# A change to a kernel

A Trainium2 kernel in raw Bass. Each change is traced through the code before it is run; then its result is given, and at the end why.

## The inputs

From the reference program:

~~~python
kernel_name = 'mk_xattn_ffn_d1_seqx_r4_aa7a8a'
~~~

The reference program's inputs, by name, type and shape:

~~~text
x: float32 [4, 512, 512]
ctx_2048: float32 [4, 512, 512]
L0_xattn_ln_w: float32 [512]
L0_xattn_ln_b: float32 [512]
L0_xattn_wq: float32 [2048, 512]
L0_xattn_wq_scale: float32 []
L0_xattn_q_in_scale: float32 [512]
L0_xattn_wqx: float32 [2048, 512]
L0_xattn_wqx_scale: float32 []
L0_xattn_qx_in_scale: float32 [512]
L0_xattn_wk: float32 [1024, 512]
L0_xattn_wk_scale: float32 []
L0_xattn_k_in_scale: float32 [512]
L0_xattn_wv: float32 [1024, 512]
L0_xattn_wv_scale: float32 []
L0_xattn_v_in_scale: float32 [512]
L0_xattn_w_kv_x: float32 [2048, 512]
L0_xattn_qln_w: float32 [128]
L0_xattn_qln_b: float32 [128]
L0_xattn_kln_w: float32 [128]
L0_xattn_kln_b: float32 [128]
L0_xattn_qxln_w: float32 [128]
L0_xattn_qxln_b: float32 [128]
L0_xattn_kxln_w: float32 [128]
L0_xattn_kxln_b: float32 [128]
L0_xattn_wproj: float32 [512, 4096]
L0_xattn_proj_w_scale: float32 []
L0_xattn_proj_in_scale: float32 []
L0_xattn_proj_smooth: float32 [4096]
L0_ffn_wq_gate: int32 [1408, 512]
L0_ffn_s_gate: float32 [1408]
L0_ffn_wq_up: int32 [1408, 512]
L0_ffn_s_up: float32 [1408]
L0_ffn_wq_down: int32 [512, 1408]
L0_ffn_s_down: float32 [512]
~~~

## The kernel

This version passes the check below. Parts that the changes do not touch are left out, as marked.

~~~python
from contextlib import ExitStack
import numpy as np
import concourse.bass as bass
from concourse import mybir
F32 = mybir.dt.float32
BF16 = mybir.dt.bfloat16
I16 = mybir.dt.int16
I32 = mybir.dt.int32
ALU = mybir.AluOpType
ACT = mybir.ActivationFunctionType
AX_X = mybir.AxisListType.X
P = 128
B, T, DM = 4, 512, 512
NTOK = B * T
G, D = 8, 128
HPG = 2
NH = G * HPG
CH = DM // P
TT = T // P
HID = 1408
HC = HID // P
SETS = 4
GW = 8 * D
STAGE_SIZE = 4 * DM
HEADS = 2 * HPG
UNITS = HEADS * TT
TILES = 2 * TT
EPS = 1e-5
FP8_MAX = 448.0
EXPONENT = 0x7F80
MIN_BINADE = 2.0 ** -6
KEEP4 = 24.0
FREE = 1
W_FREE = 2
Z_FREE = 2 * 2
COLS = {}
# ... lines 37 to 40 left out
NCOLS = sum(n for _, n in COLS.values())
def block_kernel(nc, x, ctx_t, w_group, w_proj, w_gate, w_up, w_down, cols, s_down, out):
# ... lines 43 to 46 left out
    heads_dram = nc.dram_tensor("quantised_heads", (B, G, P, HEADS * T), BF16, kind="Internal").ap()
    stack = ExitStack()
    with stack:
        def sb(name, shape, dt):
            return stack.enter_context(nc.sbuf_tensor(name, shape, dt))
        def psum(name):
            return stack.enter_context(nc.psum_tensor(name, [P, 512], F32))
        def sem(name):
            return stack.enter_context(nc.semaphore(name))
        wide = sb("wide", [P, 65536], BF16)
        local = sb("local", [P, 35840], BF16)
        w_raw = sb("w_raw", [P, 2 * GW], F32)
        ident = sb("ident", [P, P], F32)
        col = sb("col", [P, NCOLS], F32)
        wscale = sb("wscale", [P, CH * 8], F32)
        rsmooth = sb("rsmooth", [P, NH * 2], F32)
        qscaled = sb("qscaled", [P, 4], F32)
        pscale = sb("pscale", [P, 1], F32)
        centre = sb("centre", [P, 8], F32)
        minus_half = sb("minus_half", [P, 8], F32)
        stats = sb("stats", [P, TT, 6], F32)
        moments = sb("moments", [P, TT, 2], F32)
        spread = sb("spread", [P, TT], F32)
        rstd = sb("rstd", [P, TT], F32)
        w_sum = sb("w_sum", [P, 8], F32)
        w_mean = sb("w_mean", [P, 8], F32)
        neg_max = sb("neg_max", [P, 4], F32)
        p_sum = sb("p_sum", [P, 4], F32)
        r_sum = sb("r_sum", [P, 4], F32)
        sq_sum = sb("sq_sum", [P, 2, 4], F32)
        head_var = sb("head_var", [P, 2, 4], F32)
        head_rstd = sb("head_rstd", [P, 2, 4], F32)
        class Carve:
            def __init__(self, region):
                self.region, self.at = region, 0
            def __call__(self, shape, dt):
                n = int(np.prod(shape)) * (2 if dt in (F32, I32) else 1)
                v = self.region[:, self.at:self.at + n]
# ... lines 85 to 92 left out
        def c_(name, i=0, n=1):
            at = COLS[name][0] + i
            return col[:, at:at + n]
        carve = Carve(wide)
        xq = carve([SETS, CH, NTOK], BF16)
        ctx_hi = carve([CH, NTOK], BF16)
        ctx_lo = carve([CH, NTOK], BF16)
        PART, PAR = CH * GW, 2 * CH * GW
        w_bf = carve([2 * PAR], BF16)
        carve = Carve(wide)
# ... lines 103 to 106 left out
        carve.at = 2 * CH * NTOK + SETS * CH * NTOK + PAR - G * HEADS * DM
        wp = carve([G * HEADS, DM], BF16)
        stage = carve([2, STAGE_SIZE], F32)
        carve = Carve(stage.rearrange("p a b -> p (a b)").bitcast(BF16))
# ... lines 111 to 113 left out
        carve = Carve(local)
        x_in = carve([2, TT, DM], F32)
        z1 = carve([TT, DM], F32)
        z2 = carve([TT, DM], F32)
        y4 = carve([2, SETS * T], BF16)
        mag4 = carve([SETS * T], BF16)
        sum4 = carve([SETS * T], BF16)
        ctx_raw = carve([NTOK], F32)
        rscale = carve([SETS * CH], F32)
        ln_scale = carve([SETS * CH], F32)
        ln_bias = carve([SETS * CH], F32)
        carve = Carve(local)
        qk_hi = carve([2, 2, 3, T], BF16)
        qk_lo = carve([2, 2, 3, T], BF16)
# ... lines 128 to 131 left out
        heads = carve([HEADS, T], BF16)
        y = carve([2, T], BF16)
        mag = carve([T], BF16)
        summed = carve([T], BF16)
        sq = carve([3 * D], F32)
        qn = carve([2, 3 * D], F32)
        qk_full = carve([3 * D], F32)
        p_exp = carve([2, T], F32)
        p_norm = carve([2, T], F32)
        carve = Carve(local)
        x1 = carve([2 * TT * DM], F32)
        z3 = carve([TT, DM], F32)
# ... lines 144 to 150 left out
        ps_pt = [psum(f"ps_pt{i}") for i in range(2)]
# ... lines 152 to 155 left out
        EARLY_BANKS = [*ps_pj, ps_qt]
        def raw(c):
            return w_raw[:, bass.ds((c % 2) * GW, GW)]
        waited_act = sem("waited_act")
        waited_dve = sem("waited_dve")
        cols_in = sem("cols_in")
# ... lines 162 to 166 left out
        ctx_loaded = sem("ctx_loaded")
        ctx_hi_done = sem("ctx_hi_done")
        ctx_lo_done = sem("ctx_lo_done")
        ln_step = sem("ln_step")
        ln_var = sem("ln_var")
        ln_rstd = sem("ln_rstd")
        ln_z = sem("ln_z")
        zt_done = sem("zt_done")
        y4_done = sem("y4_done")
        quant_step = sem("quant_step")
        xq_done = sem("xq_done")
        w_loaded = sem("w_loaded")
        w_step = sem("w_step")
        w_centred = sem("w_centred")
# ... lines 181 to 204 left out
        heads_done = sem("heads_done")
# ... lines 206 to 227 left out
        LN_STEPS = 2 * TT
        QUANT_STEPS = 4
        EARLY_ROW = G * HEADS - PAR // DM
        EARLY_PIECES = (G * HEADS - EARLY_ROW) // (GW // DM)
        ROWS = STAGE_SIZE // DM
        PROJ_PIECES = EARLY_ROW // ROWS
        N_STAGE = PROJ_PIECES + 2 * CH + -(-HC // ROWS)
        SLOTS = B * UNITS
        GROUP_TILES = B * TILES
        GROUP_HEADS = B * HEADS
        MAX_LAG, EXP_LAG, SUM_LAG, NORM_LAG = 1, 1, 2, 2
        TURN_LAG, HI_LAG, LO_LAG = 3, 4, 4
        PV_LAG, Y_LAG, QUANT_LAG, STORE_LAG = 6, 9, 10, 11
        SQ_LAG, VAR_LAG, QN_LAG = 1, 1, 2
        QT_LAG, QK_LAG, REST_LAG = 5, 6, 6
        PREP_FIRST, PREP_STEP = 4, 10
        SUMS_LAG, CENTRE_LAG, SCALE_LAG, W_HI_LAG, W_LO_LAG = 2, 2, 3, 4, 5
        TAIL = 4 + STORE_LAG
        EARLY_SLOTS = [2 + 5 * n for n in range(EARLY_PIECES)]
        CONVERT_LAG = 3
        STAGE_SLOTS = [SLOTS - UNITS + 2 + 2 * n for n in range(PROJ_PIECES)]
        STAGE_SLOTS += [SLOTS + CONVERT_LAG + n for n in range(TAIL - CONVERT_LAG - 3)]
        CONVERT_SLOTS = [slot + CONVERT_LAG for slot in STAGE_SLOTS]
        HEADS_SLOT = STORE_LAG + SLOTS - UNITS
        EARLY_TILES, EARLY_FIRST = 3, SLOTS + 3
        EARLY_STEP = -(-EARLY_TILES * G * HEADS // (SLOTS + TAIL - EARLY_FIRST))
        def slots(last):
            return range(SLOTS + (TAIL if last else 0))
        def unit_at(slot, lag, first):
            u = slot - lag
            return [u] if u < SLOTS and (u >= 0 or not first) else []
        def head_at(slot, lag, first):
            u = slot - lag - (TT - 1)
            return [u // TT] if u % TT == 0 and u < SLOTS and (u >= 0 or not first) else []
        def tile_at(slot, lag, first, last):
            k, odd = divmod(slot - lag - 1, 2)
            n = GROUP_TILES - TILES if last else GROUP_TILES
            return [k] if not odd and k < n and (k >= 0 or not first) else []
        def prep_at(slot, lag, last):
            return [c for c in range(CH) if PREP_FIRST + PREP_STEP * c + lag == slot and not last]
        def tile_place(k):
            return (k // TILES + 1) % 2, k % TILES
        def stage_pieces(wp_d, wg_d, wu_d, wd_d):
            pieces = []
            v = wp_d.rearrange("(f p) n -> p f n", p=P)
            for r in range(0, EARLY_ROW, ROWS):
                pieces.append((v[:, r:r + ROWS], wp[:, r:r + ROWS], 0.0))
            for k, src in enumerate((wg_d, wu_d)):
                v = src.rearrange("(c p) n -> p c n", p=P)
                for c in range(CH):
                    pieces.append((v[:, c:c + 1], wgu[:, c:c + 1, k * HID:(k + 1) * HID], -128.0))
            v = wd_d.rearrange("(c p) n -> p c n", p=P)
            for r in range(0, HC, ROWS):
                rows = slice(r, min(r + ROWS, HC))
                pieces.append((v[:, rows], wd[:, rows], -128.0))
            return pieces
        def early_piece(n):
            r = EARLY_ROW + n * (GW // DM)
            rows = slice(r, r + GW // DM)
            return w_proj.rearrange("(f p) n -> p f n", p=P)[:, rows], wp[:, rows]
# ... lines 288 to 318 left out
            def group(g, first, last):
                for slot in slots(last):
                    for c in prep_at(slot, -PREP_FIRST, last):
                        sp.wait_ge(w_loaded, 16 * (CH * g + CH + c + FREE))
                        sp.wait_ge(w_ready, CH * g + CH + c - 1 + W_FREE)
                        src = wg_chunks[bass.ds(g + 1, 1), c].rearrange("o p n -> (o p) n")
                        sp.dma_start(raw(c), src).then_inc(w_loaded, 16)
                    for H in head_at(slot, STORE_LAG, first):
                        if H % HEADS == HEADS - 1:
                            sp.wait_ge(heads_done, GROUP_HEADS * g + H + 1)
                            dst = heads_dram[H // HEADS % B, bass.ds(g + H // GROUP_HEADS, 1)]
                            sp.dma_start(dst.rearrange("o p n -> (o p) n"), heads.rearrange("p h t -> p (h t)"))\
                                .then_inc(heads_stored, 16)
                    if last and slot in EARLY_SLOTS:
                        n = EARLY_SLOTS.index(slot)
                        if n == 0:
                            sp.wait_ge(w_ready, CH * G + W_FREE)
                        sp.wait_ge(w_loaded, 16 * (CH * G + n + FREE))
                        if n >= 2:
                            sp.wait_ge(early_done, n - 1)
                        src, dst = early_piece(n)
                        sp.dma_start(raw(n).rearrange("p (r w) -> p r w", w=DM), src).then_inc(w_loaded, 16)
                    if last and slot in STAGE_SLOTS:
                        if slot == STAGE_SLOTS[0]:
                            sp.wait_ge(proj_done, GROUP_TILES * G)
                        stage_load(STAGE_SLOTS.index(slot))
                    if last and slot == HEADS_SLOT:
                        sp.wait_ge(heads_stored, 16 * (B * (G - 1) + 1 + FREE))
                        sp.dma_start(heads_in.rearrange("p g h t -> p g (h t)"),
                                     heads_dram[0].rearrange("g p n -> p g n")).then_inc(heads_back, 16)
                        sp.dma_start(x_res[:], x_tiles[0]).then_inc(x_back, 16)
# ... lines 350 to 357 left out
            def store(b, tt):
                sp.wait_ge(out_ready, TT * b + tt + 1)
                dst = out_tiles[b, tt] if isinstance(b, int) else out_tiles[bass.ds(b, 1), tt].rearrange("o p d -> (o p) d")
                sp.dma_start(dst, y_out[:, tt % 2]).then_inc(out_stored[tt % 2], 16)
# ... lines 362 to 375 left out
        def _(pe):
# ... lines 377 to 386 left out
            def w_at(par, part, c, at, n):
                start = part * PART + c * GW + at
                return w_bf[:, bass.ds(par * PAR, PAR)][:, start:start + n]
            def project(b, i, half, par, t):
                c0 = i % TT
                tok = slice(b * T + c0 * P, b * T + (c0 + 1) * P)
                dst = ps_pj[i % 2]
                if half == 0 and not (isinstance(t, int) and t < 2):
                    pe.wait_ge(qn_done, t - 1)
                cross = i >= TT
                jobs = []
                if not cross:
                    jobs.append((0, 256, [(xq[:, 0, c, tok], c, part) for c in range(CH) for part in range(2)]))
                    jobs.append((256, 128, [(xq[:, 2, c, tok], c, part) for c in range(CH) for part in range(2)]))
                    jobs.append((384, 128, [(xq[:, 3, c, tok], c, part) for c in range(CH) for part in range(2)]))
                else:
                    jobs.append((0, 256, [(xq[:, 1, c, tok], c, part) for c in range(CH) for part in range(2)]))
                    jobs.append((256, 256, [(ctx_hi[:, c, tok], c, part) for c in range(CH) for part in range(2)] +
                                           [(ctx_lo[:, c, tok], c, 0) for c in range(CH)]))
                for at, n, terms in (jobs[:1] if half == 0 else jobs[1:]):
                    for k, (lhs, c, part) in enumerate(terms):
                        last = mm(dst[:, at:at + n], lhs, w_at(par, part, c, cross * 512 + at, n),
                                  start=(k == 0), stop=(k == len(terms) - 1))
                if half == 1:
                    last.then_inc(proj_done, 1)
            def out_matmul(bank, tt, f):
                last = mm(bank[:], heads_in[:, f // HEADS, f % HEADS, tt * P:(tt + 1) * P], wp[:, f],
                          start=(f == 0), stop=(f == G * HEADS - 1))
                if f == G * HEADS - 1:
                    last.then_inc(pj_done, 1)
            def turn_qk(i, t):
                pe.wait_ge(qn_done, t + 1)
                pe.wait_ge(full_done, t)
                for h in range(3):
                    last = tr(ps_qt[:, h * D:(h + 1) * D], qn[:, i % 2, h * D:(h + 1) * D], ident[:])
                last.then_inc(qt_done, 1)
            pe.wait_ge(w_ready, CH + W_FREE)
            pe.wait_ge(xq_done, B * CH)
            pe.wait_ge(ctx_lo_done, CH + FREE)
            for i in range(TILES):
                for half in range(2):
                    project(0, i, half, 0, i)
                if i >= 1:
                    turn_qk(i - 1, i - 1)
            turn_qk(TILES - 1, TILES - 1)
            def group(g, first, last):
                for slot in slots(last):
                    for u in unit_at(slot, PV_LAG + TT - 1, first):
                        H, tc = u // TT, u % TT
                        b, head = H // HEADS, H % HEADS
                        cross = head // HPG
                        if tc == 0:
                            pe.wait_ge(ptlo_done, SLOTS * g + TT * (H + 1))
                            pe.wait_ge(y_done, GROUP_HEADS * g + H + FREE)
                        vh, vl = v_hi[:, b % 2, cross, tc], v_lo[:, b % 2, cross, tc]
                        ph, pl = pt_hi[:, H % 2, tc], pt_lo[:, H % 2, tc]
                        mm(ps_o[:], vh, ph, start=(tc == 0), stop=False)
                        mm(ps_o[:], vh, pl, start=False, stop=False)
                        last_mm = mm(ps_o[:], vl, ph, start=False, stop=(tc == TT - 1))
                        if tc == TT - 1:
                            last_mm.then_inc(pv_done, 1)
                    for k in tile_at(slot, QT_LAG, first, last):
                        turn_qk(tile_place(k)[1], GROUP_TILES * g + TILES + k)
                    k, half = slot // 2, slot % 2
                    if k < (GROUP_TILES - TILES if last else GROUP_TILES):
                        b, i = k // TILES, k % TILES
                        if k == GROUP_TILES - TILES and half == 0:
                            pe.wait_ge(w_ready, CH * g + 2 * CH + W_FREE)
                        project((b + 1) % B, i, half, (g + 1) % 2 if b == B - 1 else g % 2, GROUP_TILES * g + TILES + k)
                    if last and slot >= EARLY_FIRST:
                        if slot == EARLY_FIRST:
                            pe.wait_ge(early_done, EARLY_PIECES)
                            pe.wait_ge(stage_done, PROJ_PIECES)
                            pe.wait_ge(heads_back, 16)
                            pe.wait_ge(full_done, GROUP_TILES * G)
                            pe.wait_ge(qn_done, GROUP_TILES * G)
                        at = EARLY_STEP * (slot - EARLY_FIRST)
                        for n in range(at, min(at + EARLY_STEP, EARLY_TILES * G * HEADS)):
                            out_matmul(EARLY_BANKS[n // (G * HEADS)], n // (G * HEADS), n % (G * HEADS))
                    for u in unit_at(slot, 0, first):
                        b, head, qt = u // UNITS, u // TT % HEADS, u % TT
                        cross, hh = head // HPG, head % HPG
                        if u % (UNITS // 2) == 0:
                            pe.wait_ge(qklo_done, TILES * (B * g + b) + TT * (1 + cross))
                        if not first or u >= 2:
                            pe.wait_ge(exp_done, SLOTS * g + u - 1)
                        qs = slice(qt * P, (qt + 1) * P)
                        q_h, q_l = qk_hi[:, b % 2, cross, hh, qs], qk_lo[:, b % 2, cross, hh, qs]
                        k_h, k_l = qk_hi[:, b % 2, cross, 2], qk_lo[:, b % 2, cross, 2]
                        mm(ps_s[u % 2][:], q_h, k_h, start=True, stop=False)
                        mm(ps_s[u % 2][:], q_h, k_l, start=False, stop=False)
                        mm(ps_s[u % 2][:], q_l, k_h, start=False, stop=True).then_inc(s_done, 1)
                    for u in unit_at(slot, TURN_LAG, first):
                        pe.wait_ge(norm_done, SLOTS * g + u + 1)
                        if not first or u >= 2:
                            pe.wait_ge(ptlo_done, SLOTS * g + u - 1)
                        for tc in range(TT):
                            last_tr = tr(ps_pt[u % 2][:, tc * P:(tc + 1) * P], p_norm[:, u % 2, tc * P:(tc + 1) * P],
                                         ident[:])
                        last_tr.then_inc(pt_done, 1)
# ... lines 487 to 541 left out
        def _(act):
            a = nc.scalar.activation
            act.sem_inc(y_done, FREE)
            def weight_hi(par, c, count):
                act.wait_ge(w_scaled, count)
                act.sem_inc(waited_act, 1)
                a(w_bf[:, bass.ds(par * PAR + c * GW, GW)], raw(c), ACT.Copy).then_inc(w_hi_done, 1)
            act.wait_ge(scales_ready, 1)
            with act.Fori(0, B) as b:
                for c in range(CH):
                    act.wait_ge(zt_done, CH * b + c + 1)
                    if c >= 2:
                        act.wait_ge(xq_done, CH * b + c - 1)
                    for s in range(SETS):
                        k = s * CH + c
                        last = a(y4[:, c % 2, s * T:(s + 1) * T], ps_pt[c % 2][:], ACT.Identity,
                                 scale=ln_scale[:, k:k + 1], bias=ln_bias[:, k:k + 1])
                    last.then_inc(y4_done, 1)
                    if c == 1:
                        act.wait_ge(ctx_loaded, 16 * (b + 1))
                        act.sem_inc(waited_act, 1)
                        a(ctx_hi[:, bass.ds(b, 1)].rearrange("p o t -> p (o t)"), ctx_raw[:], ACT.Copy)\
                            .then_inc(ctx_hi_done, 1)
                    if c == 2:
                        weight_hi(0, b, b + 1)
            def squares(i, t):
                act.wait_ge(proj_done, t + 1)
                act.wait_ge(red_done, t)
                a(sq[:], ps_pj[i % 2][:, 0:3 * D], ACT.Square).then_inc(sq_done, 1)
            def v_part(b, i, t):
                a(v_hi[:, b % 2, i // TT, i % TT], ps_pj[i % 2][:, 3 * D:4 * D], ACT.Copy).then_inc(vhi_done, 1)
            def qk_part(b, i, t):
                act.wait_ge(qt_done, t + 1)
                act.wait_ge(qklo_done, t)
                cross, ts = i // TT, slice((i % TT) * P, (i % TT + 1) * P)
                w, bias = qscaled[:, 2 * cross:2 * cross + 1], qscaled[:, 2 * cross + 1:2 * cross + 2]
                kw, kb = ("kxln_w", "kxln_b") if cross else ("kln_w", "kln_b")
                q_in, k_in = ps_qt[:, 0:2 * D], ps_qt[:, 2 * D:3 * D]
                a(qk_hi[:, b % 2, cross, 0:2, ts], q_in.rearrange("p (h t) -> p h t", h=2), ACT.Identity, bias=bias, scale=w)
                a(qk_hi[:, b % 2, cross, 2, ts], k_in, ACT.Identity, bias=c_(kb), scale=c_(kw))
                a(qk_full[:, 0:2 * D], q_in, ACT.Identity, bias=bias, scale=w)
                a(qk_full[:, 2 * D:3 * D], k_in, ACT.Identity, bias=c_(kb), scale=c_(kw)).then_inc(full_done, 1)
            act.wait_ge(xq_done, B * CH)
            for i in range(TILES):
                squares(i, i)
                v_part(0, i, i)
                if i >= 1:
                    qk_part(0, i - 1, i - 1)
            qk_part(0, TILES - 1, TILES - 1)
            def convert(n):
                src, dst, offset = stage_pieces(w_proj, w_gate, w_up, w_down)[n]
                act.wait_ge(stage_loaded[n % 2], 16 * (n // 2 + 1))
                rows, width = src.shape[1], src.shape[2]
                raw = stage[:, n % 2, 0:rows * width].bitcast(src.dtype).rearrange("p (r w) -> p r w", w=width)
                a(dst, raw, ACT.Copy, bias=offset).then_inc(stage_done, 1)
            def group(g, first, last):
                for slot in slots(last):
                    for k in tile_at(slot, SQ_LAG, first, last):
                        b, i = tile_place(k)
                        t = GROUP_TILES * g + TILES + k
                        squares(i, t)
                        v_part(b, i, t)
                    for u in unit_at(slot, HI_LAG, first):
                        H, qt = u // TT, u % TT
                        act.wait_ge(pt_done, SLOTS * g + u + 1)
                        if qt == 0 and (not first or H >= 2):
                            act.wait_ge(pv_done, GROUP_HEADS * g + H - 1)
                        a(pt_hi[:, H % 2, :, qt * P:(qt + 1) * P], ps_pt[u % 2].rearrange("p (c t) -> p c t", c=TT),
                          ACT.Copy).then_inc(pthi_done, 1)
                    for k in tile_at(slot, QK_LAG, first, last):
                        qk_part(*tile_place(k), GROUP_TILES * g + TILES + k)
                    for H in head_at(slot, Y_LAG, first):
                        act.wait_ge(pv_done, GROUP_HEADS * g + H + 1)
                        if not first or H >= 2:
                            act.wait_ge(heads_done, GROUP_HEADS * g + H - 1)
                        act.sem_inc(waited_act, 1)
                        column = HEADS * (g + H // GROUP_HEADS) + H % HEADS
                        a(y[:, H % 2], ps_o[:], ACT.Copy, scale=rsmooth[:, bass.ds(column, 1)]).then_inc(y_done, 1)
                    for c in prep_at(slot, W_HI_LAG, last):
                        weight_hi((g + 1) % 2, c, CH * g + CH + c + 1)
                    for u in unit_at(slot, EXP_LAG, first):
                        act.wait_ge(max_done, SLOTS * g + u + 1)
                        if not first or u >= 2:
                            act.wait_ge(norm_done, SLOTS * g + u - 1)
                        a(p_exp[:, u % 2], ps_s[u % 2][:], ACT.Exp, bias=neg_max[:, u % 4:u % 4 + 1],
                          accum_out=p_sum[:, u % 4:u % 4 + 1]).then_inc(exp_done, 1)
                    if last and slot - CONVERT_LAG in EARLY_SLOTS:
                        n = EARLY_SLOTS.index(slot - CONVERT_LAG)
                        act.wait_ge(w_loaded, 16 * (CH * G + n + 1 + FREE))
                        src, dst = early_piece(n)
                        a(dst, raw(n).rearrange("p (r w) -> p r w", w=DM), ACT.Copy).then_inc(early_done, 1)
                    if last and slot in CONVERT_SLOTS:
                        convert(CONVERT_SLOTS.index(slot))
# ... lines 635 to 645 left out
                def h_part(m):
                    act.wait_ge(hid_done, HC * b + m + 1)
                    a(h_hi[:, m], hid[:, m % 2], ACT.Copy).then_inc(hhi_done, 1)
# ... lines 649 to 659 left out
        def _(pool):
            nc.gpsimd.memset(ident[:], 0.0).then_inc(ident_zero, 1)
            pool.wait_ge(ident_zero, 1)
            nc.gpsimd.affine_select(out=ident[:], in_=ident[:], compare_op=ALU.not_equal, fill=1.0, base=0,
                                    pattern=[[-1, P]], channel_multiplier=1).then_inc(const_ready, 1)
            nc.gpsimd.memset(minus_half[:], -0.5).then_inc(const_ready, 1)
            tt_ = nc.gpsimd.tensor_tensor
            def spread_cols(v):
                return v.unsqueeze(2).to_broadcast([P, 8, D])
            def by_head(c):
                return raw(c).rearrange("p (k d) -> p k d", k=8)
            def weight_centre(c, count):
                pool.wait_ge(w_step, 2 * count)
                tt_(by_head(c), by_head(c), spread_cols(w_mean[:]), ALU.subtract).then_inc(w_centred, 1)
            def weight_scale(c, count):
                pool.wait_ge(w_centred, count)
                tt_(by_head(c), by_head(c), spread_cols(wscale[:, bass.ds(8 * c, 8)]), ALU.mult).then_inc(w_scaled, 1)
            def power(n):
                pool.wait_ge(ln_var, n + 1)
                tt_(rstd[:], spread[:], minus_half[:, 0:TT], ALU.pow).then_inc(ln_rstd, 1)
            pool.wait_ge(const_ready, 2)
            pool.wait_ge(scales_ready, 1)
            power(0)
            power(1)
            def prepare_weights(b):
                weight_centre(b, b + 1)
                weight_scale(b, b + 1)
            def rests(b):
                pool.wait_ge(w_hi_done, b + 1)
                tt_(w_bf[:, bass.ds(b * GW + PART, GW)], raw(b), w_bf[:, bass.ds(b * GW, GW)], ALU.subtract)\
                    .then_inc(w_ready, 1)
                pool.wait_ge(ctx_hi_done, b + 1)
                tt_(ctx_lo[:, bass.ds(b, 1)].rearrange("p o t -> p (o t)"), ctx_raw[:],
                    ctx_hi[:, bass.ds(b, 1)].rearrange("p o t -> p (o t)"), ALU.subtract).then_inc(ctx_lo_done, 1)
            with pool.Fori(0, B - 1) as b:
                power(2 * b + 2)
                prepare_weights(b)
                power(2 * b + 3)
                rests(b)
            prepare_weights(B - 1)
            rests(B - 1)
            def head_power(i, t):
                pool.wait_ge(var_done, t + 1)
                tt_(head_rstd[:, i % 2, 0:3], head_var[:, i % 2, 0:3], minus_half[:, 0:3], ALU.pow).then_inc(rstd_done, 1)
            def qk_rest(b, i, t):
                pool.wait_ge(full_done, t + 1)
                cross, ts = i // TT, slice((i % TT) * P, (i % TT + 1) * P)
                tt_(qk_lo[:, b % 2, cross, :, ts], qk_full[:].rearrange("p (h t) -> p h t", h=3),
                    qk_hi[:, b % 2, cross, :, ts], ALU.subtract).then_inc(qklo_done, 1)
            for i in range(TILES):
                head_power(i, i)
                if i >= 1:
                    qk_rest(0, i - 1, i - 1)
            qk_rest(0, TILES - 1, TILES - 1)
            def group(g, first, last):
                for slot in slots(last):
                    for c in prep_at(slot, CENTRE_LAG, last):
                        weight_centre(c, CH * g + CH + c + 1)
                    for c in prep_at(slot, SCALE_LAG, last):
                        weight_scale(c, CH * g + CH + c + 1)
                    for k in tile_at(slot, VAR_LAG, first, last):
                        head_power(tile_place(k)[1], GROUP_TILES * g + TILES + k)
                    for u in unit_at(slot, NORM_LAG, first):
                        pool.wait_ge(rsum_done, SLOTS * g + u + 1)
                        if not first or u >= 2:
                            pool.wait_ge(pt_done, SLOTS * g + u - 1)
                        tt_(p_norm[:, u % 2], p_exp[:, u % 2], r_sum[:, u % 4:u % 4 + 1].to_broadcast([P, T]), ALU.mult)\
                            .then_inc(norm_done, 1)
                    for k in tile_at(slot, REST_LAG, first, last):
                        qk_rest(*tile_place(k), GROUP_TILES * g + TILES + k)
# ... lines 730 to 739 left out
        def _(dve):
# ... lines 741 to 764 left out
            dve.wait_ge(scales_ready, 1)
            def weight_sums(c, count):
                dve.wait_ge(w_loaded, 16 * (count + FREE))
                v.tensor_reduce(w_sum[:], raw(c).rearrange("p (k d) -> p k d", k=8), AX_X, ALU.add).then_inc(w_step, 1)
                dve.wait_ge(w_step, 2 * count - 1)
                v.tensor_tensor(w_mean[:], w_sum[:], centre[:], ALU.mult).then_inc(w_step, 1)
            def weight_lo(par, c, count):
                dve.wait_ge(w_hi_done, count)
                hi = w_bf[:, bass.ds(par * PAR + c * GW, GW)]
                lo = w_bf[:, bass.ds(par * PAR + c * GW + PART, GW)]
                v.tensor_tensor(lo, raw(c), hi, ALU.subtract).then_inc(w_ready, 1)
            def ln_stats(src):
                for tt in range(TT):
                    v.bn_stats(stats[:, tt], src(tt)).then_inc(ln_step, 1)
            def ln_variance(n):
                dve.wait_ge(ln_step, LN_STEPS * n + TT)
                dve.sem_inc(waited_dve, 1)
                for tt in range(TT):
                    v.bn_aggr(moments[:, tt], stats[:, tt]).then_inc(ln_step, 1)
                dve.wait_ge(ln_step, LN_STEPS * (n + 1))
                v.tensor_scalar(spread[:], moments[:, :, 1], EPS, None, ALU.add).then_inc(ln_var, 1)
            def ln_apply(n, src, dst):
                dve.wait_ge(ln_rstd, n + 1)
                for tt in range(TT):
                    last = v.tensor_scalar(dst[:, tt], src(tt), moments[:, tt, 0:1], rstd[:, tt:tt + 1],
                                           ALU.subtract, ALU.mult)
                last.then_inc(ln_z, 1)
            def layer_norm(n, src, dst):
                ln_stats(src)
                ln_variance(n)
                ln_apply(n, src, dst)
            def quantise(n, dst, val, magnitude, total, signal, free=None):
                at = QUANT_STEPS * n
                v.tensor_scalar(val, val, FP8_MAX, -FP8_MAX, ALU.min, ALU.max).then_inc(quant_step, 1)
                dve.wait_ge(quant_step, at + 1)
                v.tensor_scalar(magnitude.bitcast(I16), val.bitcast(I16), EXPONENT, None, ALU.bitwise_and)\
                    .then_inc(quant_step, 1)
                dve.wait_ge(quant_step, at + 2)
                v.tensor_scalar(magnitude, magnitude, MIN_BINADE, KEEP4, ALU.max, ALU.mult).then_inc(quant_step, 1)
                dve.wait_ge(quant_step, at + 3)
                v.tensor_tensor(total, val, magnitude, ALU.add).then_inc(quant_step, 1)
                dve.wait_ge(quant_step, at + 4)
                if free:
                    free()
                shape = dst.shape
                if len(shape) == 3:
                    total = total.rearrange("p (s t) -> p s t", t=shape[2])
                    magnitude = magnitude.rearrange("p (s t) -> p s t", t=shape[2])
                v.tensor_tensor(dst, total, magnitude, ALU.subtract).then_inc(signal, 1)
            def x_at(b):
                xb = local[:, bass.ds((b % 2) * (2 * TT * DM), 2 * TT * DM)].bitcast(F32)
                return lambda tt: xb[:, tt * DM:(tt + 1) * DM]
            def z1_at(tt):
                return z1[:, tt]
            def quantise_chunk(b, c):
                dve.wait_ge(y4_done, CH * b + c + 1)
                quantise(CH * b + c, xq[:, :, c, bass.ds(b * T, T)], y4[:, c % 2], mag4, sum4, xq_done)
            dve.wait_ge(x_loaded, 16 * (1 + FREE))
            layer_norm(0, x_at(0), z1)
            dve.wait_ge(ln_z, 1 + Z_FREE)
            layer_norm(1, z1_at, z2)
            with dve.Fori(0, B - 1) as b:
                weight_sums(b, b + 1)
                n = 2 * b + 2
                dve.wait_ge(x_loaded, 16 * (b + 2 + FREE))
                dve.sem_inc(waited_dve, 1)
                ln_stats(x_at(b + 1))
                quantise_chunk(b, 0)
                ln_variance(n)
                quantise_chunk(b, 1)
                ln_apply(n, x_at(b + 1), z1)
                dve.wait_ge(ln_z, n + 1 + Z_FREE)
                dve.sem_inc(waited_dve, 1)
                ln_stats(z1_at)
                quantise_chunk(b, 2)
                ln_variance(n + 1)
                quantise_chunk(b, 3)
                dve.wait_ge(zt_done, CH * (b + 1))
                ln_apply(n + 1, z1_at, z2)
            weight_sums(B - 1, B)
            for c in range(CH):
                quantise_chunk(B - 1, c)
            def head_variance(i, t):
                dve.wait_ge(sq_done, t + 1)
                v.tensor_reduce(sq_sum[:, i % 2, 0:3], sq[:].rearrange("p (h d) -> p h d", h=3), AX_X, ALU.add)\
                    .then_inc(red_done, 1)
                dve.wait_ge(red_done, t + 1)
                v.tensor_scalar(head_var[:, i % 2, 0:3], sq_sum[:, i % 2, 0:3], 1.0 / D, EPS, ALU.mult, ALU.add)\
                    .then_inc(var_done, 1)
            def v_rest(b, i, t):
                dve.wait_ge(vhi_done, t + 1)
                v.tensor_tensor(v_lo[:, b % 2, i // TT, i % TT], ps_pj[i % 2][:, 3 * D:4 * D],
                                v_hi[:, b % 2, i // TT, i % TT], ALU.subtract).then_inc(vlo_done, 1)
            def head_norm(i, t):
                dve.wait_ge(rstd_done, t + 1)
                if not isinstance(t, int) or t >= 2:
                    dve.wait_ge(qt_done, t - 1)
                v.tensor_tensor(qn[:, i % 2].rearrange("p (h d) -> p h d", h=3),
                                ps_pj[i % 2][:, 0:3 * D].rearrange("p (h d) -> p h d", h=3),
                                head_rstd[:, i % 2, 0:3].unsqueeze(2).to_broadcast([P, 3, D]), ALU.mult)\
                    .then_inc(qn_done, 1)
            for i in range(TILES):
                head_variance(i, i)
                v_rest(0, i, i)
                head_norm(i, i)
            def group(g, first, last):
                for slot in slots(last):
                    for c in prep_at(slot, SUMS_LAG, last):
                        weight_sums(c, CH * g + CH + c + 1)
                    for u in unit_at(slot, MAX_LAG, first):
                        dve.wait_ge(s_done, SLOTS * g + u + 1)
                        v.tensor_reduce(neg_max[:, u % 4:u % 4 + 1], ps_s[u % 2][:], AX_X, ALU.max, negate=True)\
                            .then_inc(max_done, 1)
                    for H in head_at(slot, QUANT_LAG, first):
                        head = H % HEADS
                        dve.wait_ge(y_done, GROUP_HEADS * g + H + 1 + FREE)
                        def stored():
                            if head == 0:
                                dve.wait_ge(heads_stored, 16 * (B * g + H // HEADS + FREE))
                        quantise(B * CH + GROUP_HEADS * g + H, heads[:, head], y[:, H % 2], mag, summed, heads_done, stored)
                    for u in unit_at(slot, SUM_LAG, first):
                        dve.wait_ge(exp_done, SLOTS * g + u + 1)
                        v.reciprocal(r_sum[:, u % 4:u % 4 + 1], p_sum[:, u % 4:u % 4 + 1]).then_inc(rsum_done, 1)
                    for c in prep_at(slot, W_LO_LAG, last):
                        weight_lo((g + 1) % 2, c, CH * g + CH + c + 1)
                    for k in tile_at(slot, QN_LAG, first, last):
                        head_norm(tile_place(k)[1], GROUP_TILES * g + TILES + k)
                    for k in tile_at(slot, VAR_LAG, first, last):
                        head_variance(tile_place(k)[1], GROUP_TILES * g + TILES + k)
                    for u in unit_at(slot, LO_LAG, first):
                        H, qt = u // TT, u % TT
                        dve.wait_ge(pthi_done, SLOTS * g + u + 1)
                        dst = slice(qt * P, (qt + 1) * P)
                        v.tensor_tensor(pt_lo[:, H % 2, :, dst], ps_pt[u % 2].rearrange("p (c t) -> p c t", c=TT),
                                        pt_hi[:, H % 2, :, dst], ALU.subtract).then_inc(ptlo_done, 1)
                    for k in tile_at(slot, VAR_LAG, first, last):
                        v_rest(*tile_place(k), GROUP_TILES * g + TILES + k)
# ... lines 902 to 905 left out
            def x1_at(b, tt):
                if isinstance(b, int):
                    at = (b % 2) * TT * DM + tt * DM
                    return x1[:, at:at + DM]
                return x1[:, bass.ds((b % 2) * (TT * DM) + tt * DM, DM)]
# ... lines 911 to 947 left out
def kernel(**inputs):
# ... lines 949 to 953 left out
    def per_group(w, n):
        return w.reshape(G, n, DM).transpose(0, 2, 1)
# ... lines 956 to 961 left out
    def column(v):
        return np.broadcast_to(v.reshape(1, 1), (P, 1))
    def chunked(v):
        return v.reshape(-1, P).T
# ... lines 966 to 986 left out
    args = [nc.dram_tensor(n, v.shape, mybir.dt.from_np(v.dtype), kind="ExternalInput").ap() for n, v in arrays.items()]
    out = nc.dram_tensor("out", (NTOK, DM), F32, kind="ExternalOutput").ap()
# ... lines 989 to 992 left out
~~~

## The check

Each version is built for the chip and then run in the instruction-level simulator with its race detector on. The run must end, and the outputs must be finite and agree with the reference within bounds. A version can fail by a data race, a semaphore race, a deadlock, NaN or inf, wrong values, a read of memory that it has not written, or a refusal by the build. The simulator fills memory that was never written with NaN and refuses most reads of bytes that still belong to an earlier tile.

## Change 1, to the kernel above

~~~diff
--- before.py
+++ after.py
@@ -55,6 +55,8 @@
             return stack.enter_context(nc.semaphore(name))
         wide = sb("wide", [P, 65536], BF16)
         local = sb("local", [P, 35840], BF16)
+        ln_scale = sb("ln_scale", [P, SETS * CH], F32)
+        ln_bias = sb("ln_bias", [P, SETS * CH], F32)
         w_raw = sb("w_raw", [P, 2 * GW], F32)
         ident = sb("ident", [P, P], F32)
         col = sb("col", [P, NCOLS], F32)
@@ -63,7 +65,7 @@
         qscaled = sb("qscaled", [P, 4], F32)
         pscale = sb("pscale", [P, 1], F32)
         centre = sb("centre", [P, 8], F32)
-        minus_half = sb("minus_half", [P, 8], F32)
+        minus_half = sb("minus_half", [P, TT], F32)
         stats = sb("stats", [P, TT, 6], F32)
         moments = sb("moments", [P, TT, 2], F32)
         spread = sb("spread", [P, TT], F32)
@@ -73,6 +75,7 @@
         neg_max = sb("neg_max", [P, 4], F32)
         p_sum = sb("p_sum", [P, 4], F32)
         r_sum = sb("r_sum", [P, 4], F32)
+        neg_mean, shift = p_sum, r_sum
         sq_sum = sb("sq_sum", [P, 2, 4], F32)
         head_var = sb("head_var", [P, 2, 4], F32)
         head_rstd = sb("head_rstd", [P, 2, 4], F32)
@@ -116,12 +119,10 @@
         z1 = carve([TT, DM], F32)
         z2 = carve([TT, DM], F32)
         y4 = carve([2, SETS * T], BF16)
-        mag4 = carve([SETS * T], BF16)
-        sum4 = carve([SETS * T], BF16)
+        mag4 = carve([2, SETS * T], BF16)
+        sum4 = carve([2, SETS * T], BF16)
         ctx_raw = carve([NTOK], F32)
-        rscale = carve([SETS * CH], F32)
-        ln_scale = carve([SETS * CH], F32)
-        ln_bias = carve([SETS * CH], F32)
+        rscale = mag4[:, 0, 0:2 * SETS * CH].bitcast(F32)
         carve = Carve(local)
         qk_hi = carve([2, 2, 3, T], BF16)
         qk_lo = carve([2, 2, 3, T], BF16)
@@ -133,11 +134,11 @@
         y = carve([2, T], BF16)
         mag = carve([T], BF16)
         summed = carve([T], BF16)
+        p_exp = carve([2, T], F32)
+        p_norm = carve([2, T], F32)
         sq = carve([3 * D], F32)
         qn = carve([2, 3 * D], F32)
         qk_full = carve([3 * D], F32)
-        p_exp = carve([2, T], F32)
-        p_norm = carve([2, T], F32)
         carve = Carve(local)
         x1 = carve([2 * TT * DM], F32)
         z3 = carve([TT, DM], F32)
@@ -170,11 +171,13 @@
         ln_step = sem("ln_step")
         ln_var = sem("ln_var")
         ln_rstd = sem("ln_rstd")
+        ln_shift = sem("ln_shift")
         ln_z = sem("ln_z")
         zt_done = sem("zt_done")
         y4_done = sem("y4_done")
         quant_step = sem("quant_step")
-        xq_done = sem("xq_done")
+        xq_even = sem("xq_even")
+        xq_odd = sem("xq_odd")
         w_loaded = sem("w_loaded")
         w_step = sem("w_step")
         w_centred = sem("w_centred")
@@ -421,14 +424,18 @@
                     last = tr(ps_qt[:, h * D:(h + 1) * D], qn[:, i % 2, h * D:(h + 1) * D], ident[:])
                 last.then_inc(qt_done, 1)
             pe.wait_ge(w_ready, CH + W_FREE)
-            pe.wait_ge(xq_done, B * CH)
-            pe.wait_ge(ctx_lo_done, CH + FREE)
+            pe.wait_ge(xq_even, CH // 2)
+            pe.wait_ge(xq_odd, CH // 2 + FREE)
             for i in range(TILES):
+                if i == TT:
+                    pe.wait_ge(ctx_lo_done, CH + FREE)
                 for half in range(2):
                     project(0, i, half, 0, i)
                 if i >= 1:
                     turn_qk(i - 1, i - 1)
             turn_qk(TILES - 1, TILES - 1)
+            pe.wait_ge(xq_even, B * CH // 2)
+            pe.wait_ge(xq_odd, B * CH // 2 + FREE)
             def group(g, first, last):
                 for slot in slots(last):
                     for u in unit_at(slot, PV_LAG + TT - 1, first):
@@ -547,23 +554,36 @@
                 act.sem_inc(waited_act, 1)
                 a(w_bf[:, bass.ds(par * PAR + c * GW, GW)], raw(c), ACT.Copy).then_inc(w_hi_done, 1)
             act.wait_ge(scales_ready, 1)
-            with act.Fori(0, B) as b:
-                for c in range(CH):
-                    act.wait_ge(zt_done, CH * b + c + 1)
-                    if c >= 2:
-                        act.wait_ge(xq_done, CH * b + c - 1)
-                    for s in range(SETS):
-                        k = s * CH + c
-                        last = a(y4[:, c % 2, s * T:(s + 1) * T], ps_pt[c % 2][:], ACT.Identity,
-                                 scale=ln_scale[:, k:k + 1], bias=ln_bias[:, k:k + 1])
-                    last.then_inc(y4_done, 1)
-                    if c == 1:
-                        act.wait_ge(ctx_loaded, 16 * (b + 1))
-                        act.sem_inc(waited_act, 1)
-                        a(ctx_hi[:, bass.ds(b, 1)].rearrange("p o t -> p (o t)"), ctx_raw[:], ACT.Copy)\
-                            .then_inc(ctx_hi_done, 1)
-                    if c == 2:
-                        weight_hi(0, b, b + 1)
+            def second_norm(b):
+                act.wait_ge(ln_shift, b + 1)
+                act.sem_inc(waited_act, 1)
+                for tt in range(TT):
+                    last = a(z2[:, tt], z1[:, tt], ACT.Identity, scale=rstd[:, tt:tt + 1], bias=shift[:, tt:tt + 1])
+                last.then_inc(ln_z, 1)
+            def scale_chunk(b, c):
+                act.wait_ge(zt_done, CH * b + c + 1)
+                if c >= 2:
+                    act.wait_ge(quant_step, QUANT_STEPS * (CH * b + c - 1))
+                for s in range(SETS):
+                    k = s * CH + c
+                    last = a(y4[:, c % 2, s * T:(s + 1) * T], ps_pt[c % 2][:], ACT.Identity,
+                             scale=ln_scale[:, k:k + 1], bias=ln_bias[:, k:k + 1])
+                last.then_inc(y4_done, 1)
+            def ctx_part(b):
+                act.wait_ge(ctx_loaded, 16 * (b + 1))
+                act.sem_inc(waited_act, 1)
+                a(ctx_hi[:, bass.ds(b, 1)].rearrange("p o t -> p (o t)"), ctx_raw[:], ACT.Copy).then_inc(ctx_hi_done, 1)
+            second_norm(0)
+            with act.Fori(0, B - 1) as b:
+                scale_chunk(b, 0)
+                scale_chunk(b, 1)
+                ctx_part(b)
+                scale_chunk(b, 2)
+                weight_hi(0, b, b + 1)
+                scale_chunk(b, 3)
+                second_norm(b + 1)
+                act.wait_ge(quant_step, QUANT_STEPS * CH * (b + 1))
+                act.sem_inc(waited_act, 1)
             def squares(i, t):
                 act.wait_ge(proj_done, t + 1)
                 act.wait_ge(red_done, t)
@@ -581,13 +601,20 @@
                 a(qk_hi[:, b % 2, cross, 2, ts], k_in, ACT.Identity, bias=c_(kb), scale=c_(kw))
                 a(qk_full[:, 0:2 * D], q_in, ACT.Identity, bias=bias, scale=w)
                 a(qk_full[:, 2 * D:3 * D], k_in, ACT.Identity, bias=c_(kb), scale=c_(kw)).then_inc(full_done, 1)
-            act.wait_ge(xq_done, B * CH)
+            scale_chunk(B - 1, 0)
+            weight_hi(0, B - 1, B)
+            scale_chunk(B - 1, 1)
+            ctx_part(B - 1)
+            scale_chunk(B - 1, 2)
+            scale_chunk(B - 1, 3)
             for i in range(TILES):
                 squares(i, i)
                 v_part(0, i, i)
                 if i >= 1:
                     qk_part(0, i - 1, i - 1)
             qk_part(0, TILES - 1, TILES - 1)
+            act.wait_ge(xq_odd, B * CH // 2 + FREE)
+            act.wait_ge(xq_even, B * CH // 2)
             def convert(n):
                 src, dst, offset = stage_pieces(w_proj, w_gate, w_up, w_down)[n]
                 act.wait_ge(stage_loaded[n % 2], 16 * (n // 2 + 1))
@@ -679,8 +706,17 @@
                 tt_(rstd[:], spread[:], minus_half[:, 0:TT], ALU.pow).then_inc(ln_rstd, 1)
             pool.wait_ge(const_ready, 2)
             pool.wait_ge(scales_ready, 1)
+            def second_power(b):
+                power(2 * b + 1)
+                pool.wait_ge(ln_rstd, 2 * b + 2)
+                tt_(shift[:], neg_mean[:], rstd[:], ALU.mult).then_inc(ln_shift, 1)
+            def odd_chunk(b, c):
+                pool.wait_ge(quant_step, QUANT_STEPS * (CH * b + c + 1))
+                tt_(xq[:, :, c, bass.ds(b * T, T)], sum4[:, 1].rearrange("p (s t) -> p s t", t=T),
+                    mag4[:, 1].rearrange("p (s t) -> p s t", t=T), ALU.subtract).then_inc(xq_odd, 1)
+            pool.sem_inc(xq_odd, FREE)
             power(0)
-            power(1)
+            second_power(0)
             def prepare_weights(b):
                 weight_centre(b, b + 1)
                 weight_scale(b, b + 1)
@@ -694,10 +730,13 @@
             with pool.Fori(0, B - 1) as b:
                 power(2 * b + 2)
                 prepare_weights(b)
-                power(2 * b + 3)
+                odd_chunk(b, 1)
+                second_power(b + 1)
                 rests(b)
+                odd_chunk(b, 3)
             prepare_weights(B - 1)
             rests(B - 1)
+            odd_chunk(B - 1, 1)
             def head_power(i, t):
                 pool.wait_ge(var_done, t + 1)
                 tt_(head_rstd[:, i % 2, 0:3], head_var[:, i % 2, 0:3], minus_half[:, 0:3], ALU.pow).then_inc(rstd_done, 1)
@@ -708,6 +747,8 @@
                     qk_hi[:, b % 2, cross, :, ts], ALU.subtract).then_inc(qklo_done, 1)
             for i in range(TILES):
                 head_power(i, i)
+                if i == 0:
+                    odd_chunk(B - 1, 3)
                 if i >= 1:
                     qk_rest(0, i - 1, i - 1)
             qk_rest(0, TILES - 1, TILES - 1)
@@ -776,12 +817,14 @@
             def ln_stats(src):
                 for tt in range(TT):
                     v.bn_stats(stats[:, tt], src(tt)).then_inc(ln_step, 1)
-            def ln_variance(n):
+            def ln_variance(n, second=False):
                 dve.wait_ge(ln_step, LN_STEPS * n + TT)
                 dve.sem_inc(waited_dve, 1)
                 for tt in range(TT):
                     v.bn_aggr(moments[:, tt], stats[:, tt]).then_inc(ln_step, 1)
                 dve.wait_ge(ln_step, LN_STEPS * (n + 1))
+                if second:
+                    v.tensor_scalar(neg_mean[:], moments[:, :, 0], -1.0, None, ALU.mult)
                 v.tensor_scalar(spread[:], moments[:, :, 1], EPS, None, ALU.add).then_inc(ln_var, 1)
             def ln_apply(n, src, dst):
                 dve.wait_ge(ln_rstd, n + 1)
@@ -793,36 +836,39 @@
                 ln_stats(src)
                 ln_variance(n)
                 ln_apply(n, src, dst)
-            def quantise(n, dst, val, magnitude, total, signal, free=None):
+            def quantise(n, val, magnitude, total, free=None):
                 at = QUANT_STEPS * n
                 v.tensor_scalar(val, val, FP8_MAX, -FP8_MAX, ALU.min, ALU.max).then_inc(quant_step, 1)
                 dve.wait_ge(quant_step, at + 1)
+                if free:
+                    free()
                 v.tensor_scalar(magnitude.bitcast(I16), val.bitcast(I16), EXPONENT, None, ALU.bitwise_and)\
                     .then_inc(quant_step, 1)
                 dve.wait_ge(quant_step, at + 2)
                 v.tensor_scalar(magnitude, magnitude, MIN_BINADE, KEEP4, ALU.max, ALU.mult).then_inc(quant_step, 1)
                 dve.wait_ge(quant_step, at + 3)
                 v.tensor_tensor(total, val, magnitude, ALU.add).then_inc(quant_step, 1)
-                dve.wait_ge(quant_step, at + 4)
-                if free:
-                    free()
-                shape = dst.shape
-                if len(shape) == 3:
-                    total = total.rearrange("p (s t) -> p s t", t=shape[2])
-                    magnitude = magnitude.rearrange("p (s t) -> p s t", t=shape[2])
-                v.tensor_tensor(dst, total, magnitude, ALU.subtract).then_inc(signal, 1)
             def x_at(b):
                 xb = local[:, bass.ds((b % 2) * (2 * TT * DM), 2 * TT * DM)].bitcast(F32)
                 return lambda tt: xb[:, tt * DM:(tt + 1) * DM]
             def z1_at(tt):
                 return z1[:, tt]
             def quantise_chunk(b, c):
-                dve.wait_ge(y4_done, CH * b + c + 1)
-                quantise(CH * b + c, xq[:, :, c, bass.ds(b * T, T)], y4[:, c % 2], mag4, sum4, xq_done)
+                n = CH * b + c
+                dve.wait_ge(y4_done, n + 1)
+                def free():
+                    if c % 2:
+                        dve.wait_ge(xq_odd, CH // 2 * b + c // 2 + FREE)
+                quantise(n, y4[:, c % 2], mag4[:, c % 2], sum4[:, c % 2], free)
+                if c % 2 == 0:
+                    dve.wait_ge(quant_step, QUANT_STEPS * (n + 1))
+                    v.tensor_tensor(xq[:, :, c, bass.ds(b * T, T)], sum4[:, 0].rearrange("p (s t) -> p s t", t=T),
+                                    mag4[:, 0].rearrange("p (s t) -> p s t", t=T), ALU.subtract).then_inc(xq_even, 1)
             dve.wait_ge(x_loaded, 16 * (1 + FREE))
             layer_norm(0, x_at(0), z1)
             dve.wait_ge(ln_z, 1 + Z_FREE)
-            layer_norm(1, z1_at, z2)
+            ln_stats(z1_at)
+            ln_variance(1, True)
             with dve.Fori(0, B - 1) as b:
                 weight_sums(b, b + 1)
                 n = 2 * b + 2
@@ -837,13 +883,8 @@
                 dve.sem_inc(waited_dve, 1)
                 ln_stats(z1_at)
                 quantise_chunk(b, 2)
-                ln_variance(n + 1)
+                ln_variance(n + 1, True)
                 quantise_chunk(b, 3)
-                dve.wait_ge(zt_done, CH * (b + 1))
-                ln_apply(n + 1, z1_at, z2)
-            weight_sums(B - 1, B)
-            for c in range(CH):
-                quantise_chunk(B - 1, c)
             def head_variance(i, t):
                 dve.wait_ge(sq_done, t + 1)
                 v.tensor_reduce(sq_sum[:, i % 2, 0:3], sq[:].rearrange("p (h d) -> p h d", h=3), AX_X, ALU.add)\
@@ -863,10 +904,15 @@
                                 ps_pj[i % 2][:, 0:3 * D].rearrange("p (h d) -> p h d", h=3),
                                 head_rstd[:, i % 2, 0:3].unsqueeze(2).to_broadcast([P, 3, D]), ALU.mult)\
                     .then_inc(qn_done, 1)
+            weight_sums(B - 1, B)
+            for c in range(CH):
+                quantise_chunk(B - 1, c)
             for i in range(TILES):
                 head_variance(i, i)
                 v_rest(0, i, i)
-                head_norm(i, i)
+                if i >= 1:
+                    head_norm(i - 1, i - 1)
+            head_norm(TILES - 1, TILES - 1)
             def group(g, first, last):
                 for slot in slots(last):
                     for c in prep_at(slot, SUMS_LAG, last):
@@ -881,7 +927,11 @@
                         def stored():
                             if head == 0:
                                 dve.wait_ge(heads_stored, 16 * (B * g + H // HEADS + FREE))
-                        quantise(B * CH + GROUP_HEADS * g + H, heads[:, head], y[:, H % 2], mag, summed, heads_done, stored)
+                        n = B * CH + GROUP_HEADS * g + H
+                        quantise(n, y[:, H % 2], mag, summed)
+                        dve.wait_ge(quant_step, QUANT_STEPS * (n + 1))
+                        stored()
+                        v.tensor_tensor(heads[:, head], summed, mag, ALU.subtract).then_inc(heads_done, 1)
                     for u in unit_at(slot, SUM_LAG, first):
                         dve.wait_ge(exp_done, SLOTS * g + u + 1)
                         v.reciprocal(r_sum[:, u % 4:u % 4 + 1], p_sum[:, u % 4:u % 4 + 1]).then_inc(rsum_done, 1)
~~~

### Trace

**Step 1. The hunks in order.**
- `ln_scale` and `ln_bias` become their own tensors (64 B per partition each).
- `minus_half` shrinks to [P, TT].
- `neg_mean, shift` alias `p_sum, r_sum`.
- `mag4` and `sum4` get two slots. `ctx_raw` moves. `rscale` aliases the head of `mag4`.
- `p_exp` and `p_norm` are carved before `sq`, `qn`, `qk_full`.
- `ln_shift` is added, and `xq_done` splits into `xq_even` and `xq_odd`.
- PE starts batch 0 after only that batch's xq. The `ctx_lo_done` wait moves to i == TT, and full xq waits precede the groups.
- ACT takes the second norm's apply, and its last batch is peeled. Its xq waits move after the prologue.
- Pool computes `shift` and the final subtract of odd chunks.
- DVE: `quantise` loses its last step, `ln_variance` writes `neg_mean`, and `head_norm` is delayed one tile.

**Step 2. Layout of `local` (bf16 elements).**
- Phase one: x_in 0-8192, z1 to 12288, z2 to 16384, y4 to 20480, mag4 to 24576, sum4 to 28672, ctx_raw to 32768.
- Phase two: qk_hi to 6144 and qk_lo to 12288. Four carves are left out; taking v_hi/v_lo at 2048 each and pt_hi/pt_lo at 4096 each gives 24576. Then heads to 26624, y 27648, mag 28160, summed 28672, p_exp 30720, p_norm 32768, sq 33536, qn 35072, qk_full 35840. The sum equals the region exactly, which confirms those sizes.
- sq, qn and qk_full now lie above every phase-one buffer.

**Step 3. Can the early prologue overwrite live data?**
- `v_part(0, 0, 0)` writes 12288 up, over z2. ACT passed `zt_done` 16 in `scale_chunk(B - 1, 3)`, so the last transposes are finished. `v_rest` follows `vhi_done`.
- qk_hi covers x_in, and qk_lo covers x_in and z1. z1's last reader is ACT's `second_norm(3)`, and Pool's write follows `full_done`.
- y4, mag4 and sum4 are covered only by pt_hi, pt_lo, heads, y, mag and summed, all group-phase. ACT first waits `xq_odd` 8+1 and `xq_even` 8; the DVE writes follow `pthi_done` or `y_done`.
- p_exp and p_norm cover ctx_raw. PE passed `ctx_lo_done` before any score, and Exp follows `max_done`. Nothing live is hit.

**Step 4. The second norm.**
- b = 0: DVE's norm 0 takes `ln_z` to 4+1 = 5. The second variance takes `ln_var` to 2. Pool's `power(1)` takes `ln_rstd` to 2, Pool waits for 2, then writes shift. ACT takes `ln_z` to 6.
- Loop b = 0, n = 2: DVE's apply makes 7 and waits for n+1+4 = 7. Could ACT's next increment meet that? It needs `ln_var` 4, which DVE raises after this wait. b = 2 waits for 11 in the same way.
- DVE's increment to 7 lies behind `y4_done` 2, itself after ACT's 6, so the two incrementing engines are ordered.
- `neg_mean` has no increment of its own. The following `spread` instruction on DVE carries `ln_var`; the Trainium skill (VectorE and TensorE pages) gives that queue strict FIFO and a pipeline flush before the next start. Pool also reads it only after the later `ln_rstd` wait.

**Step 5. Reuse of rstd, shift, z1, z2.**
- `power(2b+2)` overwrites rstd after `ln_var` 2b+3, which DVE raises after `y4_done` CH*b+1. That comes after `second_norm(b)`.
- z1 is rewritten after chunk 1's `y4_done`. z2 is rewritten by `second_norm(b+1)`, after ACT's wait on `zt_done` CH*b+4, which replaces DVE's deleted wait.
- p_sum and r_sum are written under their attention names only after `ln_shift` and the whole norm chain.
- PE's opening z2 transposes are left out. Even if they relied only on ln_z for a new batch, that increment follows chunk 3's ps_pt reads on ACT.

**Step 6. Slots of y4, mag4, sum4.**
- `scale_chunk(b, 2)` waits 4*(4b+1), all four steps of chunk 0; step 4 is y4's last read. Chunks 0 and 1 have no such wait. The loop tail waits 16(b+1): 16, 32, 48. The peeled batch stands behind 48.
- Odd slot: chunk (0,1) waits `xq_odd` 1, given by `pool.sem_inc`. (0,3) waits 2, (1,1) waits 3, (3,3) waits 8. Each equals Pool's preceding odd chunk. The wait stands before the magnitude write, so both mag4 and sum4 are protected.
- Pool waits 4(4b+c+1): 8, 16, ..., 64, exactly the fourth step. The even subtract waits for the same on DVE. Heads keep four steps each with n from 16, so no count drifts.

**Step 7. Does Pool's order close a cycle?**
- DVE (3,3) needs `odd_chunk(3,1)`, which is behind `rests(3)`. That needs `w_hi_done` 4 and `ctx_hi_done` 4, and ACT issues both before `scale_chunk(3,2)`. No cycle.
- `head_power(0)` stands before `odd_chunk(3,3)`. It needs `var_done` 1, hence sq and PE's first projection, which asks `xq_odd` 3 only. DVE's chunk (3,3) does not need its own odd subtract. Pool goes on.
- `second_norm(b+1)` needs the variance after chunk (b,2), which ACT has already issued.

**Step 8. Delayed `head_norm`.**
- Order on DVE: variance 0, v_rest 0, variance 1, v_rest 1, norm 0, and so on. PE's project(2) waits `qn_done` 1; norm 0 needs only projections 0 and 1.
- `turn_qk(i-1)` follows project(i), so norm i-1 can run. ps_pj[i%2] is refilled after norm i-2, itself after v_rest i-2.
- head_var and head_rstd slots are reused after variance i+1, which follows norm i-1 and its `rstd_done`. The final `head_norm(7)` drains before `turn_qk(7)`.

**Step 9. xq reads.** Batch 0 needs `xq_even` 2 and `xq_odd` 2+1; both are waited. Other batches write disjoint columns. The groups start behind 8 and 9. Cross tiles start at i = 4, where `ctx_lo_done` 5 is waited.

**Step 10. Legality, space, omitted lines.**
- The new Pool operands are all SBUF. ACT's [P,1] scale and bias are legal. `rscale` is 32 bf16 = 16 fp32 at an aligned offset; its setup uses are left out, and mag4's first write comes after `scales_ready`.
- Space grows by 128-16 = 112 B. The printed tensors without `col` reach 212020 of 212992 B: 131072+71680+8192+512 = 211456, plus 128+128+128 and 436 of small ones. That leaves 972-128 = 844 B, or 211 columns, before any padding. NCOLS is left out, so the total cannot be closed.
- ACT's `rstd*z1 + shift` differs from the old form only in rounding.

**Step 11. Weighing.** No fault was found. The riskiest new access is Pool's read of `mag4[:, 1]` and `sum4[:, 1]` against DVE's next odd chunk, closed by `dve.wait_ge(xq_odd, CH // 2 * b + c // 2 + FREE)`. What remains is the unseen `col` size and the omitted setup. The forecast is a pass.

Verdict before the run: it passes the check (chance of passing: 83 in 100).

### Result

The version passed the check.

## Why change 1 passed

A near version failed with a data race:

~~~text
RaceCondition: Single-core race (core 0)
WRITE(local) without proper synchronization with prior op READ(local) which is DVE instruction #91, but this WRITE is only synchronized with DVE instructions through #87.
Prior Instruction I-11869 : DVE TensorTensor wait:S[quant_step]>=R[DVE_tmp_11866] out=[dt.bfloat16@local_set+26624:[[35840, 128], [1, 2048]]] in=[dt.bfloat16@local_set+18432:[[35840, 128], [1, 2048]], dt.bfloat16@local_set+22528:[[35840, 128], [1, 2048]]] op=AluOpType.add  update:S[quant_step]++1
[cut]
~~~

From that version to this one:

~~~diff
--- before.py
+++ after.py
@@ -583,4 +583,6 @@
                 scale_chunk(b, 3)
                 second_norm(b + 1)
+                act.wait_ge(quant_step, QUANT_STEPS * CH * (b + 1))
+                act.sem_inc(waited_act, 1)
             def squares(i, t):
                 act.wait_ge(proj_done, t + 1)
~~~

The easiest place to break was `y4[:, 1]` across a batch boundary. For c < 2, `scale_chunk` has no `quant_step` wait. Its `zt_done` traces back through PE's opening z2 transposes (left out) to ACT's `second_norm(b + 1)`, fed by `ln_variance(n + 1, True)`, which DVE issues before `quantise_chunk(b, 3)`. Nothing on that chain covers chunk 3's reads.

In the old kernel `ln_apply(n + 1, z1_at, z2)` came after `quantise_chunk(b, 3)` on DVE, so the next `zt_done` implied that the chunk was past.

The line that keeps it right is `act.wait_ge(quant_step, QUANT_STEPS * CH * (b + 1))`: 16, 32, 48, each the fourth step of chunk (b, 3), whose add is the last read of y4.

The near version lacks this line and the `sem_inc` after it. The message's prior read is an add from local+18432, which is `y4[:, 1]`, and +22528, `mag4[:, 1]`, into +26624, `sum4[:, 1]`. That is an odd chunk's step four. The message does not name the writer; likely it is ACT's `scale_chunk(b + 1, 1)`. "#91 ... only through #87" fits the four steps of chunk 3 after the `spread` write that raises `ln_var`.

The rule, from the code and the message: a write must be ordered after every earlier read of the same bytes.

On a chip. No chip run of this version is shown, and a pass in the simulator leaves that open.

The trace in hindsight. Step 6 decided it: "The loop tail waits 16(b+1): 16, 32, 48", with the peeled batch behind 48. It did not say which slot depends on that tail, and step 11 named a Pool read as the riskiest access instead.
Step 10 is false: "reach 212020 of 212992 B". Its own parts, 211456 + 384 + 436, give 212276 of about 212,800, leaving about 500 B, or about 130 fp32 columns; "844 B, or 211 columns" is wrong too. The pass shows that the real total fits.
Step 4 leans on the pipeline flush for `neg_mean`; the VectorE page says the flush is not a data-visibility fence, so the pass settles this for the checker only.
Steps 2, 5 and 10 rested on left-out carves, z2 transposes and setup.

To carry over. When a producer step moves to another engine, list the buffers that the old step's queue position protected, here the last odd slot of y4 read after the new signal's source, and find an explicit wait for each across the loop boundary.
